# A change to a kernel

A Trainium2 kernel in Tile. Each change is traced through the code before it is run; then its result is given, and at the end why.

## The inputs

From the reference program:

~~~python
kernel_name = 'mk_seq_postln_d2_jaxref_r8_f2ff04'
~~~

The reference program's inputs, by name, type and shape:

~~~text
L0_attn_x: float32 [2, 1024, 128]
L0_attn_Wq: float32 [128, 128]
L0_attn_bq: float32 [128]
L0_attn_Wk: float32 [128, 128]
L0_attn_bk: float32 [128]
L0_attn_Wv: float32 [128, 1024]
L0_attn_bv: float32 [1024]
L0_attn_gamma: float32 [128]
L0_attn_beta: float32 [128]
L0_ffn_w1_w: float32 [512, 128]
L0_ffn_w1_s: float32 [512]
L0_ffn_w2_w: float32 [512, 128]
L0_ffn_w2_s: float32 [512]
L0_ffn_h1_w: float32 [512, 512]
L0_ffn_h1_s: float32 [512]
L0_ffn_h2_w: float32 [512, 512]
L0_ffn_h2_s: float32 [512]
L0_ffn_w3_w: float32 [128, 512]
L0_ffn_w3_s: float32 [128]
L1_attn_Wq: float32 [128, 128]
L1_attn_Wk: float32 [128, 128]
L1_attn_Wv: float32 [128, 128]
L1_attn_conv_q: float32 [128, 4]
L1_attn_conv_k: float32 [128, 4]
L1_attn_conv_v: float32 [128, 4]
L1_attn_Wb: float32 [128, 4]
L1_attn_fir_short: float32 [4, 32, 3]
L1_attn_fir_long: float32 [4, 32, 31]
L1_attn_Wg: float32 [128, 4]
L1_attn_bg: float32 [4]
L1_attn_Wl: float32 [128, 12]
L1_attn_bl: float32 [12]
L1_attn_log_temp: float32 [4]
L1_attn_rms_w: float32 [32]
L1_attn_Wo: float32 [128, 128]
L1_ffn_k0: bool [256, 512]
L1_ffn_k1: bool [512, 512]
L1_ffn_k2: bool [512, 128]
L1_ffn_s0: float32 []
L1_ffn_s1: float32 []
L1_ffn_s2: float32 []
~~~

## The kernel

This version passes the check below. Parts that the changes do not touch are left out, as marked.

~~~python
import bisect
import heapq
from contextlib import ExitStack
import concourse.bass as bass
import concourse.tile as tile
from concourse import mybir
from concourse._compat import with_exitstack
F32 = mybir.dt.float32
F32R = mybir.dt.float32r
U8 = mybir.dt.uint8
AF = mybir.ActivationFunctionType
ALU = mybir.AluOpType
AX = mybir.AxisListType
MARK = HOOK = None
RUN = {'dummies': True, 'target': 3733.1600, 'rewarm': False, 'switch': 48514.8000}
TURNS = 5
AHEAD = {
    "ffn0": {"00": 114.739, "01": 79.0168, "10": 93.113, "11": 16.0},
    "ffn0b": {"00": 28.2844, "01": 46.0158, "10": 3.8711, "11": -177.442},
    "ffn0c": {"00": 7.2297, "01": 25.7048, "10": -2.4362, "11": -60.4919},
    "ffn1": {"00": -191.539, "01": -121.481, "10": -24.0187, "11": 13.6298},
    "ffn1b": {"00": -284.165, "01": -22.3296, "10": -26.57, "11": -37.1254},
    "ffn1c": {"00": -256.6, "01": -72.7131, "10": -43.7013, "11": -63.3199},
    "l1T": {"00": 58.5553, "01": 22.3564, "10": -115.222, "11": -15.058},
    "l1fir": {"00": 17.0418, "01": -65.313, "10": -9.4956, "11": -94.8684},
    "l1gate": {"00": 17.4596, "01": 74.4737, "10": -71.5563, "11": -51.9871},
    "l1gram": {"00": 71.0216, "01": 57.0343, "10": -34.4912, "11": -131.985},
    "l1inv": {"00": 101.529, "01": 187.238, "10": 97.6443, "11": -28.7276},
    "l1out": {"00": 8.2038, "01": 36.0016, "10": -49.0412, "11": -16.0023},
    "l1prep": {"00": 54.5467, "01": 18.6949, "10": -147.8, "11": -271.429},
    "l1rms": {"00": 19.507, "01": -139.242, "10": 56.2064, "11": -6.9188},
    "l1scan": {"00": 163.921, "01": -154.275, "10": -73.3537, "11": 123.217},
    "l1v": {"00": -45.706, "01": -14.4063, "10": -35.6576, "11": -265.782},
    "l1wu": {"00": 79.4419, "01": -19.5293, "10": -135.414, "11": -46.8271},
    "norm_in": {"0": 132.526, "1": 94.3253},
    "pass1": {"0": -45.1577, "1": -30.2813, "2": -37.2483, "3": 95.0868, "4": 22.2969, "5": -1.3221, "6": 36.2671, "7": 34.121},
    "pass2": {"0": -76.6421, "1": -27.8145, "2": 96.4425, "3": 23.5257, "4": 37.498, "5": 101.764, "6": 71.2041, "7": 34.7045},
    "post": {"00": 115.214, "01": 91.5204, "10": 25.9715, "11": 449.774},
    "prep": {"": 90.1269},
    "stacks": {"00": 12.9701, "01": -34.2909, "10": 54.0568, "11": 10.2821},
    "stk": {"0": -41.2247, "1": -35.7513, "2": 76.077, "3": 65.1726, "4": -27.8862, "5": 37.4738, "6": -56.9189, "7": 103.575},
    "warm": {"": 115.175},
    "weights": {"": 146.31},
}
HALVES, RU = 1, 1
KW = 40
ZLO, CVG, XH, TR, FE = 0, 1, 1, 5, 1
O1, O2, O3, O4 = 0, 1, 1, 1
LEND = (4, 2)
PPB, LEAD, OFF, S1, S2 = 8, 16, 2, 3, 2
ATT_US = 0.01
NI = 26
TB = 4
FA0 = 1
EARLY = {"fa": 2, "la": 1}
BANKS = (1, 2, 1, 1)
XJ = {"0": 3, "l": 1, "1": 3}
PLAN = [
    [("0", 0), ("0", 1), ("0", 2), ("0", 3), ("1", 0), ("1", 1), ("1", 2), ("1", 3)],
    [("l", 0), ("l", 3)],
    [("l", 1)],
    [("l", 2)],
]
GROUPS = [(0, 0), (0, 1), (1, 0), (1, 1)]
C_GAMMA, C_BETA, C_BQK = 0, 1, 2
C_W1S, C_W2S, C_H1S, C_H2S, C_W3S = 4, 8, 12, 16, 20
C_CQ, C_CK, C_CV, C_FS, C_RMS, C_LT, C_GB, C_S0, C_S1, C_S2, C_M16, C_EV, C_OD, C_B3, C_ONE = 21, 25, 29, 33, 36, 37, 38, 39, 40, 41, 42, 43, 44, 45, 48
NSMALL = 50
M_LQ, M_LK, M_LV, M_LG, M_ID, M_QK0, M_QK1, M_WO = range(8)
LAT = {"PE": {"Activation": 197, "DVE": 196, "SP": 189}, "Activation": {"Activation": 153, "DVE": 131, "PE": 201, "Pool": 159, "SP": 134},
       "DVE": {"Activation": 128, "DVE": 127, "PE": 162, "Pool": 155, "SP": 120}, "Pool": {"Activation": 70, "DVE": 60, "PE": 182, "Pool": 88, "SP": 67},
       "SP": {"Activation": 910, "DVE": 950, "PE": 960, "Pool": 1500, "SP": 1200}}
TICK, WARM, FULL = 10240 / 3, 3060, (128, 128)
PAGE, FETCH = 256, 3600
DRAIN = 94
class Op:
    def __init__(self, ins, n):
        self.ins, self.n = ins, n
        self.preds, self.succ = {}, []
        self.table = None
        self.cols = self.occ = self.dur = self.data = self.load = self.lock = self.code = 0
        self.mode, self.dense, self.parts = None, False, [ins]
        self.e = "-"
        if ins is None:
            return
        self.e = str(ins.engine).split(".")[1]
        ap = lambda a: getattr(a, "bass_ap", None)
        self.src = [ap(a) for a in ins.ins if ap(a) is not None]
        self.dst = [ap(a) for a in ins.outs if ap(a) is not None]
        self.price()
    def price(self):
        i, kind = self.ins, type(self.ins).__name__
        def size(a):
            n = 1
            for _, c in list(a.ap)[1:]:
                n *= c
            return n
        def psum(a):
            return bass.MemoryType.PSUM in str(a.tensor.space)
        N = max(size(a) for a in self.src[:1] + self.dst)
        ptr = sum(size(a) == 1 for a in self.src[1:]) if N > 2 else 0
        e = self.e
        if e == "PE":
            n = size(self.src[0])
            full = not any(d in str(self.src[0].dtype) for d in ("float32r", "bfloat16"))
            self.mode = tuple(i.tile_size)
            self.load = min(107.0, self.mode[1] / 1.2)
            self.cols = 1.5 * n if i.is_transpose else 4 * n if full else n
            self.dense = self.mode == FULL and n == 512
            self.code = 2 if i.is_transpose or not full else 4
            if i.is_transpose:
                self.occ = max(109, n / 2.4 + 2)
            elif not full:
                self.occ = n / 2.4 + 16
            elif self.mode == (128, 32):
                self.occ = max(60, n / 0.6 + 40)
            elif self.mode == FULL:
                self.occ = max(214, n / 0.6 + 6)
            else:
                self.occ = max(78, n / 0.6 + 14) if self.mode == (32, 32) else 22
            self.dur = self.load + self.occ
            return
        if e == "SP":
            b = 4 * N * list(self.src[0].ap)[0][1]
            inside = not any(bass.MemoryType.DRAM in str(a.tensor.space) for a in self.src + self.dst)
            self.data = b / 360
            self.occ, self.dur = (560, 1275 + self.data) if inside else (400, 1100 + self.data)
            return
        if e == "Activation":
            t = (51 if psum(self.src[0]) else 93) + N / 1.2 + 93 * ptr
            f = str(getattr(i, "func", "")).split(".")[-1]
            self.table = {"Gelu": 1, "Exp": 0}.get(f)
        elif e == "DVE":
            t = {"InstBNStats": 69, "InstReciprocal": 150}.get(kind, 68) + N / (0.57 if kind == "InstStreamTranspose" else 0.96) + 61 * ptr
            sb = not any(map(psum, self.src + self.dst))
            if sb and kind in ("InstTensorScalarPtr", "InstTensorCopy", "InstMemset") and sum(size(a) > 1 for a in self.src) < 2:
                t -= N / 1.92
                self.lock = 2
            else:
                self.lock = int(sum(size(a) > 1 and not psum(a) for a in self.src) > 1)
        else:
            self.lock = 1 if kind == "InstMemset" else 2
            op = str(getattr(i, "op", ""))
            if kind == "InstMemset":
                t = 36 + N / 1.2
# ... lines 146 to 149 left out
            else:
                t = 765 if ptr == 2 and N == 128 else 175 + 0.97 * N + 75 * ptr
        self.occ = self.dur = t
class Plan:
    def __init__(self):
        self.tiles, self.turns, self.extra, self.marks, self.groups = {}, {}, [], [], []
    def pool(self, real, depth, late):
        plan = self
        class Pool:
            def tile(self, shape, dtype, name=None, tag=None, bufs=None):
                kw = {k: v for k, v in (("tag", tag), ("bufs", bufs)) if v is not None}
                t = real.tile(shape, dtype, name=name, **kw)
                key = (id(real), tag or name)
                h = t.tensor if hasattr(t, "tensor") else t
                n = plan.turns.setdefault(key, [])
                plan.tiles[h.name] = (key, len(n), bufs or depth, late)
                n.append(h.name)
                return t
        return Pool()
    def graph(self, instructions, early):
        ops = [Op(i, n) for n, i in enumerate(instructions) if str(i.engine).split(".")[1] in LAT and (len(i.ins) or len(i.outs)) and "Boundary" not in type(i).__name__]
        by = {o.ins.name: o for o in ops}
        state, users = {}, {}
        def edge(o, p, lat):
            if o is p:
                return
            old = o.preds.get(p)
            if old is None or lat is not None and lat > old:
                o.preds[p] = -1 if lat is None else lat
        def link(o, p, raw):
            if p.e == o.e and (o.e == "PE" or not raw) and o.e != "SP":
                edge(o, p, None)
            else:
                edge(o, p, LAT[p.e].get(o.e, 200))
        def box(a):
            shape = list(a.tensor.shape)
            if bass.MemoryType.DRAM in str(a.tensor.space):
                return 0, 1, a.offset, a.offset + sum(s * (c - 1) for s, c in list(a.ap)) + 1, None
            row = 1
            for s in shape[1:]:
                row *= s
            ap = list(a.ap)
            if a.dtype != a.tensor.dtype and "uint" in str(a.dtype) + str(a.tensor.dtype):
                return 0, 128, 0, row, None
            p0, f0 = divmod(a.offset, row)
            ext = sum(s * (c - 1) for s, c in ap[1:]) + 1
            big = max([(s, c) for s, c in ap[1:] if c > 1] or [(0, 1)])
            inner = ext - big[0] * (big[1] - 1)
            return p0, p0 + ap[0][1], f0, f0 + ext, (big[0], f0 % big[0], inner) if big[0] and inner < big[0] else None
        def meet(x, y):
            if x[0] >= y[1] or y[0] >= x[1] or x[2] >= y[3] or y[2] >= x[3]:
                return False
            if x[4] and y[4] and x[4][0] == y[4][0]:
                _, u, n = x[4]
                s, v, m = y[4]
                if u + n <= s and v + m <= s and (u + n <= v or v + m <= u):
                    return False
            return True
        released = {}
        def release(name):
            if name not in released:
                released[name] = list(dict.fromkeys(users.get(name, ())))
            return released[name]
        gone = None
        for o in ops:
            for a in o.src + o.dst:
                if a.tensor.name in self.tiles:
                    users.setdefault(a.tensor.name, []).append(o)
        for o in ops:
            for w, L in ((False, o.src), (True, o.dst)):
                for a in L:
                    name = a.tensor.name
# ... lines 222 to 228 left out
                    else:
                        edge(o, users[name][0], None)
                    ps = bass.MemoryType.PSUM in str(a.tensor.space)
                    if w:
                        if n >= bufs:
# ... lines 234 to 237 left out
                        elif late:
                            if gone is None:
                                gone = Op(None, o.n - 0.5)
                                for t, (k, _, _, _) in self.tiles.items():
                                    if k[0] in early:
                                        for p in release(t):
                                            edge(gone, p, 200)
# ... lines 245 to 271 left out
        for o in ops:
# ... lines 273 to 278 left out
            if h is not o:
                h.parts.append(o.ins)
        ops = [o for o in ops if head.get(o, o) is o]
        for o in ops:
            if o.mode in ((64, 32), FULL) and len(o.parts) > 1:
                o.occ, o.cols = o.occ * len(o.parts), o.cols * len(o.parts) * (1 if o.mode == FULL else 0.4)
                o.dur = o.load + o.occ
        for o in ops:
            o.code *= len(o.parts)
            for p, l in o.preds.items():
                p.succ.append((o, l))
        left = {o: len(o.preds) for o in ops}
        free = [o for o in ops if not o.preds]
        for o in free:
            for s, _ in o.succ:
                left[s] -= 1
                if not left[s]:
                    free.append(s)
        assert len(free) == len(ops)
        for o in reversed(free):
            o.cp = max([s.cp + (o.occ if l < 0 else o.dur + l) for s, l in o.succ] or [o.dur])
        self.ops, self.gone = ops, gone
    def back(self):
        ops = self.ops
        preds = {o: [] for o in ops}
        for o in ops:
            for s, l in o.succ:
                preds[s].append((o, (0.0 if l < 0 else o.dur + l) + s.occ - o.occ))
        left = {o: len(o.succ) for o in ops}
        est, start = dict.fromkeys(ops, 0.0), {}
        ready = {e: [] for e in list(LAT) + ["-"]}
        free = dict.fromkeys(ready, 0.0)
        num = {o: n for n, o in enumerate(sorted(ops, key=lambda o: o.n))}
        end = {o: self.start[o] + o.occ for o in ops}
        pend, times = [(0.0, num[o], o) for o in ops if not o.succ], [0.0]
        heapq.heapify(pend)
        while len(start) < len(ops):
            t = heapq.heappop(times)
            while times and times[0] <= t:
                heapq.heappop(times)
            again = True
            while again:
                again = False
                while pend and pend[0][0] <= t:
                    o = heapq.heappop(pend)[2]
                    heapq.heappush(ready[o.e], (-end[o], -num[o], o))
                for e, q in ready.items():
                    while free[e] <= t and q:
                        o = heapq.heappop(q)[2]
                        start[o], free[e] = t, t + o.occ
                        heapq.heappush(times, free[e])
                        for p, l in preds[o]:
                            est[p] = max(est[p], t + l)
                            left[p] -= 1
                            if not left[p]:
                                heapq.heappush(pend, (est[p], -num[p], p))
                                heapq.heappush(times, max(t, est[p]))
                                again = again or est[p] <= t
        return {o: -(start[o] + o.occ) for o in ops}
    def run(self, rank, switch=0, dummies=False, target=0, rewarm=False, least=-1):
        ops = self.ops
        left = {o: len(o.preds) for o in ops}
        est, start, done = dict.fromkeys(ops, 0.0), {}, set()
        ready = {e: {} for e in list(LAT) + ["-"]}
        pend, times = [], [0.0]
        free, cnt, order = dict.fromkeys(ready, 0.0), {}, {e: [] for e in ready}
        table, idle, gone_at, queue = 0, 0, None, 0
        mode, end = None, 0.0
        recent, busy = [], 0
        hold = {"DVE": (0.0, 0), "Pool": (0.0, 0)}
        left_in, next_at = PAGE, FETCH
        todo = sum(o.e == "PE" for o in ops)
        def count(t, o, cols):
            j = int(t // TICK)
            f = min(1.0, ((j + 1) * TICK - t) / max(o, 1))
            cnt[j] = cnt.get(j, 0) + cols * f
            cnt[j + 1] = cnt.get(j + 1, 0) + cols * (1 - f)
            recent.append((t, cols))
        def mature(t):
            while pend and pend[0][0] <= t:
                o = heapq.heappop(pend)[2]
                heapq.heappush(ready[o.e].setdefault(o.mode, []), (rank(o), o.n, o))
        for o in ops:
            if not o.preds:
                pend.append((0.0, o.n, o))
        heapq.heapify(pend)
        while len(done) < len(ops):
            t = heapq.heappop(times)
            while times and times[0] <= t:
                heapq.heappop(times)
            mature(t)
            for e, qs in ready.items():
                while free[e] <= t:
                    o, x = None, 1
                    late = next_at - t if e == "PE" else 0
                    best = [(q[0][0] + (switch if k != mode and e == "PE" else 0)
                             + (1e9 if late > 300 and q[0][2].code > left_in - (12 if q[0][2].code > 4 else 0) else 0), q[0][1], k)
                            for k, q in qs.items() if q]
                    if e == "PE":
                        j = int(t // TICK)
                        warm = cnt.get(j - 1, 0) >= least
                        x = 1 if warm else 2
                        while recent and recent[0][0] < t - TICK + 100:
                            busy -= recent.pop(0)[1]
                        wait = best and min(best)[0] > 5e8
                        idler = dummies and warm and todo and gone_at is not None and t > gone_at + 2000
                        if idler and wait and late > 400 and left_in > 2:
                            order[e].append(FULL)
                            idle += 1
                            end = max(t + 107, end + (DRAIN + 107 if mode != FULL else 0)) + 216
                            mode, left_in = FULL, left_in - 2
                            free[e] = end - 107
                            count(end - 216, 216, 512)
# ... lines 392 to 394 left out
                        if busy < target and (warm or rewarm) and not wait:
# ... lines 396 to 398 left out
                            elif not best and idler:
                                small = mode == (32, 32)
                                order[e].append((32, 32) if small else FULL)
                                idle += 1
                                load, cols = (27, 512) if small else (107, 512)
                                end = max(t + load, end + (DRAIN + 107 if mode not in (FULL, (32, 32)) else 0)) + 216
                                mode = (32, 32) if small else FULL
                                left_in -= 8 if small else 2
                                if left_in < 0:
                                    end = max(end, next_at + 216)
                                    left_in, next_at = left_in + PAGE, end - 216 + FETCH
                                free[e] = end - load
# ... lines 411 to 474 left out
        self.order, self.start, self.idle = order, start, idle
        return max(start[o] + o.dur for o in ops)
@with_exitstack
def body(ctx: ExitStack, tc: tile.TileContext, A, out, dbg=None):
    nc = tc.nc
    PS = bass.MemoryType.PSUM
    plan, early, alive = Plan(), set(), []
    NG = len(GROUPS)
    def mark(label):
        plan.marks.append((len(nc.cur_bb.bb.instructions), label))
        if MARK:
            MARK(nc, label)
    def pool(name, bufs=1, space=None, stack=ctx, **kw):
        if space is not None:
            kw["space"] = space
        real = stack.enter_context(tc.tile_pool(name=name, bufs=bufs, **kw))
        if stack is not ctx:
            early.add(id(real))
        alive.append(real)
        return plan.pool(real, bufs, "reuse_waits" in kw)
    const = pool("const")
    dram = pool("dram", 1, bass.MemoryType.DRAM)
# ... lines 497 to 500 left out
    def ffn_bufs(nm, banks, stack, wb=3, **kw):
        F = Work()
        F.nm = "f" + nm
        F.wb = wb
        F.ps = [pool(f"psf{nm}", banks, PS, stack, **kw)]
        F.big = pool(f"big{nm}", 1, None, stack, **kw)
        return F
    def l1_bufs(nm, banks, stack, tb=4, **kw):
        L = Work()
        L.nm = "l" + nm
        L.tb = tb
        L.ps = [pool(f"psl{nm}", banks, PS, stack, **kw)]
        L.p = pool(f"l1p{nm}", 1, None, stack, **kw)
        return L
    def bcast(ap, n):
        return ap.unsqueeze(len(ap.shape)).to_broadcast(list(ap.shape) + [n])
    def bank(F, shape):
        F.turn += 1
        return F.ps[F.turn % len(F.ps)].tile(shape, F32, tag="ps", name="ps")
    small = const.tile([128, NSMALL], F32, name="small")
    mats = const.tile([128, 5, 128], F32, name="mats")
    masks = const.tile([128, 96], F32, name="masks")
    ident = mats[:, M_ID, :]
    mhalf = const.tile([128, 16], F32, name="mhalf")
    nc.gpsimd.memset(mhalf, -0.5)
    rest = const.tile([128, 512], mybir.dt.bfloat16, name="rest")
    nc.vector.memset(rest, 1.0)
    wg = const.tile([128, 3, 128], F32, name="wg")
    bqk = const.tile([128, 5], F32, name="bqk")
    biasv = const.tile([128, 128], F32, name="biasv")
    wo = const.tile([128, 128], F32, name="wo")
    w1h = const.tile([128, 4], F32, name="w1h")
    w12 = const.tile([128, 4], F32, name="w12")
    cvh = const.tile([128, 12], F32, name="cvh")
    gsc = const.tile([128, 2], F32, name="gsc")
    s01 = const.tile([128, 2], F32, name="s01")
    eye16 = const.tile([128, 16, 16], F32, name="eye16")
    wc = const.tile([128, 3, 4, 128], F32, name="wc") if CVG < NG else None
    wd = dram.tile([14, 128, 2, 4, 128], F32R, name="wd")
    def sc(i, n=1):
        return small[:, i:i + n]
    FA = ffn_bufs("a", FA0, ctx)
    LA = l1_bufs("a", 1, ctx, TB)
    actx = ctx.enter_context(ExitStack())
    AT = Work()
# ... lines 546 to 553 left out
    def prep_stacks(g):
        q = stk.tile([128, 1024], F32R, name=f"q{g}")
        ks = [stk.tile([128, 1024], F32R, name=f"k{g}{e}") for e in range(2)]
        for e in range(2):
            if g:
                nc.gpsimd.tensor_scalar(ks[e], sc(C_ONE + e).to_broadcast([128, 1024]), 1.0, 0.0, ALU.mult, ALU.add)
            else:
                nc.scalar.copy(ks[e][96:128], small[96:128, C_ONE + e:C_ONE + e + 1].to_broadcast([32, 1024]))
        (nc.gpsimd if g else nc.vector).memset(q[96:128, :].bitcast(F32), 0.0)
        qk_stacks.append((q, ks))
        if g < RU:
            d = LA.p.tile([128, 2, 512], F32R, tag=("kq", "ak")[g], name=f"d{g}")
            nc.gpsimd.memset((d if g else d[96:128]).bitcast(F32), 0.0)
            diffs.append(d)
    def prep_vas():
        for g in range(3):
            va = stk.tile([128, 8, 4, 32], F32, name=f"va{g}")
            nc.gpsimd.memset(va, 0.0)
            nc.gpsimd.memset(va[:, :, :, 16:17], 1.0)
            vas.append(va)
    wtmp = FA.big.tile([128, 3, 128], F32, tag="ahi", name="wtmp", bufs=2)
    ws = FA.big.tile([128, 3, 96], F32, tag="alo", name="ws", bufs=2)
    ws2 = FA.big.tile([128, 3, 96], F32, tag="alo", name="ws2", bufs=2)
    def prep_qk():
        mark("prep")
        nc.vector.tensor_scalar(wg[:, 0:2, :], wtmp[:, 0:2, :], sc(C_GAMMA), None, ALU.mult)
        nc.vector.tensor_scalar(ws2, ws, sc(C_GAMMA), None, ALU.mult)
        pb = bank(AT, [128, 5])
        nc.tensor.matmul(pb[:, 0:1], wtmp[:, 0, :], sc(C_BETA), start=True, stop=True)
        nc.tensor.matmul(pb[:, 1:2], wtmp[:, 1, :], sc(C_BETA), start=True, stop=True)
        for n in range(3):
            nc.tensor.matmul(pb[0:96, 2 + n:3 + n], ws[:, n, :], sc(C_BETA), start=True, stop=True)
        nc.vector.tensor_tensor(bqk[:, 0:2], pb[:, 0:2], sc(C_BQK, 2), ALU.add)
        nc.vector.tensor_tensor(bqk[0:96, 2:5], pb[0:96, 2:5], small[0:96, C_B3:C_B3 + 3], ALU.add)
    xd = LA.p.tile([128, 512], F32, tag="xT", name="xd")
# ... lines 589 to 604 left out
    def prep_v():
        mark("prep")
        wv = FA.big.tile([128, 1024], F32, tag="ahi", name="wv", bufs=2)
        nc.sync.dma_start(out=wv, in_=A["wv"])
        bv = FA.big.tile([1, 1024], F32, tag="alo", name="bv", bufs=2)
        nc.sync.dma_start(out=bv, in_=A["bv"])
        nc.sync.dma_start(out=masks, in_=A["masks"])
        wv8 = sm.tile([128, 128], F32, name="wv8", bufs=1)
        nc.vector.tensor_reduce(wv8, wv.rearrange("p (c i) -> p c i", i=8), AX.X, ALU.add)
        bv8 = sm.tile([1, 128], F32, name="bv8", bufs=1)
        nc.vector.tensor_reduce(bv8, bv.rearrange("p (c i) -> p c i", i=8), AX.X, ALU.add)
        nc.vector.tensor_scalar(wg[:, 2, :], wv8, sc(C_GAMMA), None, ALU.mult)
        betar = sm.tile([128, 128], F32, name="betar", bufs=1)
        nc.gpsimd.tensor_copy(betar, sc(C_BETA).to_broadcast([128, 128]))
        ones1 = sm.tile([1, 128], F32, name="ones1", bufs=1)
# ... lines 620 to 622 left out
    def prep_bv(betar, wv8, ones1, bv8):
        mark("prep")
        pb2 = bank(AT, [128, 128])
        nc.tensor.matmul(pb2, betar, wv8, start=True, stop=False)
        nc.tensor.matmul(pb2, ones1, bv8, start=False, stop=True)
        nc.scalar.copy(biasv, pb2)
    def prep_rest():
        mark("weights")
        for c in range(11):
            raw = FA.big.tile([128, 512], F32, tag="u", name="raw", bufs=2)
            nc.sync.dma_start(out=raw, in_=A["wf"][c])
            w = FA.big.tile([128, 2, 4, 128], F32R, tag="w", name="w", bufs=FA.wb)
# ... lines 635 to 644 left out
        sg = sm.tile([128, 2], F32, name="sg", bufs=1)
# ... lines 646 to 650 left out
        sg2 = sm.tile([128, 2], F32, name="sg2", bufs=1)
# ... lines 652 to 654 left out
        if wc is not None:
            nc.sync.dma_start(out=wc, in_=A["cw"].to_broadcast([128, 1536]).rearrange("p (w t c) -> p w t c", w=3, t=4))
            half = FA.big.tile([128, 3, 128], F32, tag="u", name="half", bufs=2)
# ... lines 658 to 660 left out
        ku4 = FA.big.tile([128, 7, 128], mybir.dt.uint32, tag="alo", name="ku4", bufs=2)
        nc.sync.dma_start(out=ku4, in_=A["kb"])
        ku = ku4.bitcast(U8)
        for c in range(3):
            w = FA.big.tile([128, 2, 4, 128], F32R, tag="w", name="w", bufs=FA.wb)
            for i in range(2):
# ... lines 667 to 672 left out
                else:
                    ka = FA.big.tile([128, 4, 128], F32, tag="u", name="ka", bufs=2)
                    nc.gpsimd.tensor_scalar(ka, ku[:, 0, :].rearrange("p (k n) -> p k n", k=4), 2.0, 0.0, ALU.mult, ALU.add)
                    kb = FA.big.tile([128, 4, 128], F32, tag="u", name="kb", bufs=2)
# ... lines 677 to 679 left out
    def ln(F, y, o, nt, eng=None):
        st = sm.tile([128, nt, 6], F32, tag=f"st{F.nm}{nt}", name="st")
        mv = sm.tile([128, nt, 2], F32, tag=f"mv{F.nm}{nt}", name="mv")
# ... lines 683 to 686 left out
        r = sm.tile([128, nt], F32, tag=f"r{F.nm}{nt}", name="r")
        nc.gpsimd.tensor_scalar(r, mv[:, :, 1], 1e-5, None, ALU.add)
        nc.gpsimd.tensor_tensor(r, r, mhalf[:, :nt], ALU.pow)
        if eng and O1:
            nb = sm.tile([128, nt], F32, tag=f"nb{F.nm}{nt}", name="nb")
# ... lines 692 to 695 left out
        for i in range(nt):
            (eng or nc.gpsimd).tensor_scalar(o[:, i, :], y[:, i, :], mv[:, i, 0:1], r[:, i:i + 1], ALU.subtract, ALU.mult)
    def to_feat(F, src):
        p = bank(F, [128, 512])
        for i in range(4):
            nc.tensor.transpose(p[:, i * 128:(i + 1) * 128], src[:, i, :], ident)
        return p
    xhTs, hls = {}, {}
    def norm_in(b):
        mark(f"norm_in:{b}")
        xt = xp.tile([128, 8, 128], F32, tag="hi" if XH else "xt", name="xt")
        xv = A["x"][b].rearrange("(u r) d -> u r d", r=8)
        for i in range(2):
            nc.sync.dma_start(out=xt[:, 4 * i:4 * i + 4, :], in_=xv[:, 4 * i:4 * i + 4, :])
            if b == 0 and i == 0:
                nc.sync.dma_start(out=small, in_=A["small"])
                nc.sync.dma_start(out=ws, in_=A["ws"])
                nc.sync.dma_start(out=wtmp, in_=A["mats"][:, 5:8, :])
                nc.sync.dma_start(out=ident, in_=A["mats"][:, M_ID, :])
        if b == 0:
            nc.sync.dma_start(out=mats[:, 0:M_ID, :], in_=A["mats"][:, 0:M_ID, :])
        xhT = xp.tile([128, 1024], F32, tag="xhT", name="xhT")
        xhTs[b] = xhT
        for i in range(2):
            xi = xt[:, 4 * i:4 * i + 4, :]
            ln(AT, xi, xi, 4, None if b else nc.vector)
        yield
        mark(f"norm_in:{b}")
        for i in range(2):
            p = to_feat(AT, xt[:, 4 * i:4 * i + 4, :])
            nc.scalar.copy(xhT[:, i * 512:(i + 1) * 512], p)
        if b == 0:
            nc.vector.tensor_tensor(xd, xhT[:, 0:512], xhT[:, 512:1024], ALU.subtract)
    def proj(gi):
# ... lines 730 to 732 left out
        hi = xp.tile([128, 1024], F32R, tag="hi", name="hi")
        lo = xp.tile([128, 1024], F32R, tag="lo", name="lo")
# ... lines 735 to 741 left out
        if gi == 0 and RU > 1:
            d = LA.p.tile([128, 2, 512], F32R, tag="kv", name="hl")
# ... lines 744 to 748 left out
    hld = []
    def values(gi):
        b, _ = GROUPS[gi]
        mark(f"stacks:{b}0")
        for i in range(2):
            p = bank(AT, [128, 4, 128])
            for t in range(4):
                nc.tensor.matmul(p[:, t, :], xhTs[b][:, (4 * i + t) * 128:(4 * i + t + 1) * 128], wg[:, 2, :], start=True, stop=True)
            for hg in range(2):
                hs = slice(64 * hg, 64 * hg + 64)
                nc.vector.tensor_tensor(vas[(gi + hg) % 3][:, 4 * i:4 * i + 4, :, 0:16], p[:, :, hs].rearrange("p t (h d) -> p t h d", d=16),
                                        biasv[:, hs].rearrange("p (h d) -> p h d", d=16).unsqueeze(1).to_broadcast([128, 4, 4, 16]), ALU.add)
# ... lines 761 to 777 left out
    def pass1(u):
        q, ks = qk_stacks[u % 3]
        nh = 2 if u < HALVES else 1
        m2 = sm.tile([128, nh, 2, 8 // nh], F32, tag=f"m2{nh}", name="m2")
        mp = sm.tile([128, 8, 2, 2], F32, tag="mp", name="mp")
        for s in range(8):
            h, k = divmod(s, 8 // nh)
            for e in range(2):
                for i in range(2):
# ... lines 787 to 792 left out
                    elif i == 0:
                        r = LA.p.tile([128, 512], F32, tag="tmp", name="r", bufs=LA.tb)
# ... lines 795 to 806 left out
            mr = sm.tile([2 * n, 128], F32R, tag=f"mr{nh}", name="mr")
# ... lines 808 to 811 left out
    def pass2(u):
# ... lines 813 to 816 left out
        pv = psv.tile([128, 512], F32, tag="pv", name="pv")
        pend, n2 = None, 0
        nh = 2 if u < HALVES else 1
        for h, t in [(h, t) for h in range(nh) for t in range(9)]:
            now = []
            if t < 8:
                for i in ((0, 1) if nh == 1 else (h,)):
                    for e in range(2):
                        mark(f"pass2:{u}")
                        s2 = bank(FA, [128, 512]) if u < LEND[1] and n2 % 3 == 2 else ps2.tile([128, 512], F32, tag="s2", name="s2")
                        n2 += 1
                        nc.tensor.matmul(s2, ks[e][:, t * 128:(t + 1) * 128], q[:, i * 512:(i + 1) * 512], start=True, stop=True)
                        p = pp.tile([128, 512], F32, tag="p", name="p")
# ... lines 830 to 838 left out
        pvs = xp.tile([128, 512], F32, tag="pvs", name="pvs", bufs=2)
        nc.scalar.copy(pvs, pv)
        post_attn(u, pvs)
    def post_attn(u, pvs):
# ... lines 843 to 845 left out
        if pr == 0:
            xs[gi] = keep.tile([128, 4, 128], F32, name=f"x{gi}")
            nc.sync.dma_start(out=xs[gi], in_=A["x"][b, 512 * hg:512 * hg + 512, :].rearrange("(h u) d -> u h d", u=128))
        x1 = xs[gi][:, 2 * pr:2 * pr + 2, :]
        y = xp.tile([128, 2, 128], F32, tag="y", name="y", bufs=2)
# ... lines 851 to 854 left out
        rec = sm.tile([128, 4, 2, 2], F32, tag="rec", name="rec")
# ... lines 856 to 860 left out
    def mm3(p, whi, wlo, ahi, alo, nk):
        pr = ((whi, ahi), (whi, alo)) if ZLO else ((whi, ahi), (wlo, ahi), (whi, alo))
        for k in range(nk):
            for n, (w, a) in enumerate(pr):
                nc.tensor.matmul(p, w(k), a(k), start=(k == 0 and n == 0), stop=(k == nk - 1 and n == len(pr) - 1))
    def wload(F, c):
        w = F.big.tile([128, 2, 4, 128], F32R, tag="w", name="w", bufs=F.wb)
        nc.sync.dma_start(out=w.bitcast(F32), in_=wd[c].bitcast(F32))
        return w
    def t512(F, tag, dt=F32, bufs=2):
        return F.big.tile([128, 512], dt, tag=tag, name=tag, bufs=bufs)
    def t2048(F, tag):
        return F.big.tile([128, 4, 512], F32R, tag=tag, name=tag, bufs=2)
    def lo_part(m, lo, src, hi):
        (nc.gpsimd, nc.vector)[m % 2].tensor_tensor(lo, src, hi.bitcast(F32), ALU.subtract)
    def ffn0(F, gi, late):
# ... lines 877 to 898 left out
        for c0, cs in ((2, C_H1S), (6, C_H2S)):
# ... lines 900 to 904 left out
            else:
                z = F.big.tile([128, 4, 512], F32, tag="alo", name="z", bufs=2)
# ... lines 907 to 933 left out
    def back(F, p, scale, res, late):
        o = t512(F, "u")
        nc.scalar.activation(o, p, AF.Identity, scale=scale)
        q = bank(F, [128, 4, 128])
        for i in range(4):
            nc.tensor.transpose(q[:, i, :], o[:, i * 128:(i + 1) * 128], ident)
        resln(F, t512(F, "u"), q, res, late)
    def resln(F, y, q, res, late):
        y = y.rearrange("p (h d) -> p h d", d=128)
        nc.vector.tensor_tensor(y, q, res, ALU.add)
        ln(F, y, res, 4, nc.vector if late else nc.gpsimd)
    prev = {}
    def together(r):
        plan.groups.append([i.ins.name for i in r])
        return r
    def diag(p, lhsT, rhs):
        r = []
        for h in range(4):
            hs = slice(32 * h, 32 * h + 32)
            r.append(nc.tensor.matmul(p(hs), lhsT(hs), rhs(hs), start=True, stop=True, tile_position=(32 * h, 32 * h)))
        return together(r)
    def flat(ap):
        return ap.rearrange("p n g -> p (n g)")
    def l1_attn(L, gi, late):
        b, hg = GROUPS[gi]
        x2 = xs[gi]
        first = hg == 0
        pb = prev.get(b)
        side = nc.vector if late else nc.gpsimd
        def tmp(name, shape=(128, 512)):
            return L.p.tile(list(shape), F32, tag="tmp", name=name, bufs=L.tb)
        def own(tag, shape, bufs=1):
            return L.p.tile(list(shape), F32, tag=tag, name=tag, bufs=bufs)
        def own_sm(shape, tag):
            return sm.tile(shape, F32, tag=L.nm + tag, name=tag)
        def halo(tag, shape):
            return keep.tile(list(shape), F32, name=f"{tag}{gi}")
        def m(label):
            mark(f"{label}:{b}{hg}")
# ... lines 973 to 984 left out
        hx = None
        if first:
            hx = halo("hx", (128, 3))
            nc.gpsimd.tensor_copy(hx, xTh[:, 512:515])
        def conv(w, mi):
            p = bank(L, [128, 512])
            if gi >= CVG:
# ... lines 992 to 995 left out
                return th, p
            nc.tensor.matmul(p, mats[:, mi, :], xT, start=True, stop=True)
            pj = own("pj", (128, 515), 2)
            nc.gpsimd.memset(pj[:, 0:3], 0.0)
# ... lines 1000 to 1009 left out
            return th, a
        def norm(src, n):
            sq = tmp("sq", C3)
            nc.scalar.activation(sq, src, AF.Square)
            ss = own_sm([128, 16], f"ss{n}")
            nc.vector.tensor_reduce(ss, sq, AX.X, ALU.add)
            nc.gpsimd.tensor_scalar(ss, ss, 1e-6, None, ALU.add)
            r = own_sm([128, 16], f"r{n}")
            nc.gpsimd.tensor_tensor(r, ss, mhalf, ALU.pow)
            return r, ss
        def as3(ap):
            return ap.rearrange("p (n c) -> p n c", c=32)
# ... lines 1022 to 1032 left out
        p = bank(L, [128, 512])
        nc.tensor.matmul(p, mats[:, M_LG, :], xT, start=True, stop=True)
        zg = tmp("zg")
        nc.scalar.activation(zg, p, AF.Identity, scale=gsc[:, 0:1], bias=gsc[:, 1:2])
# ... lines 1037 to 1051 left out
        gm = own_sm([128, 16], "gm")
        nc.vector.tensor_reduce(gm, gC[:, :, 2:5], AX.X, ALU.max)
        ge = own_sm([128, 16, 3], "ge")
        nc.gpsimd.tensor_tensor(ge, gC[:, :, 2:5], bcast(gm, 3), ALU.subtract)
# ... lines 1056 to 1078 left out
        def inverse():
# ... lines 1080 to 1096 left out
            tt = own("tt", C3)
            for e, src, dst in ((side, nm, tt), (nc.gpsimd, nm.rearrange("p i k -> p k i"), nB)):
                xn = tmp("xn", C3)
                for i, c in ((0, C_EV), (16, C_OD)):
                    if late and O3:
                        nc.scalar.activation(xn[:, :, i:i + 16], src, AF.Identity, scale=sc(c))
                    else:
                        e.tensor_scalar(xn[:, :, i:i + 16], src, sc(c), 0.0, ALU.mult, ALU.add)
                nc.vector.transpose(flat(dst).rearrange("p (b e) -> p e b", e=16), xn)
            yield 4.0
            return nB, tt
        def values_():
            m("l1v")
            th, a = conv(2, M_LV)
            vT = own("v", (128, 514))
            if first:
                nc.gpsimd.memset(vT[:, 0:2], 0.0)
            else:
# ... lines 1115 to 1118 left out
            vC = own("vC", (128, 17, 32))
            if first:
                nc.gpsimd.memset(vC[:, 0, :], 0.0)
            else:
# ... lines 1123 to 1131 left out
        def fir_long():
# ... lines 1133 to 1140 left out
            for d in range(32):
                if d % 4 == 0:
                    toep = own(("nm", "pr")[d // 4 % 2], (128, 2, 4, 32)) if tpool is None or gi not in (1, 3) else tpool.tile([128, 2, 4, 32], F32, tag="toep", name="toep", bufs=TR)
                    nc.sync.dma_start(out=toep, in_=A["toep"][d // 4])
                for h in range(4):
                    g, e = divmod(h, 2)
                    s = slice(64 * e, 64 * e + 64)
                    row.append(nc.tensor.matmul(pf[32 * h:32 * h + 32, d, :], toep[s, g, d % 4, :], v2[g][s, :, d],
                                                start=True, stop=True, tile_position=(64 * e, 32 * h)))
                if d % 4 == 3:
                    together(row)
# ... lines 1152 to 1225 left out
        for n in range(16):
            diag(lambda s: p[s, n, :], lambda s: kC[s, n, :], lambda s: u[s, n, :])
        bb = own("an", C3)
        nc.scalar.copy(bb, p)
        qm = own("kv", (128, 16, 64))
        for i in range(2):
# ... lines 1232 to 1238 left out
        def attn_u():
            m("l1out")
            po = bank(L, [128, 16, 32])
            first = None
            for n in range(16):
                row = []
                for h in range(4):
                    s = slice(32 * h, 32 * h + 32)
                    row.append(nc.tensor.matmul(po[s, n, :], ak[s, n, 0:32], u[s, n, :], start=(n == 0), stop=late and n == 15,
                                                tile_position=(32 * h, 32 * h), skip_group_check=True))
                together(row)
                if first is None:
                    first = row[0]
                else:
                    plan.extra.append((row[0].ins.name, first.ins.name))
            return po
        if late:
# ... lines 1256 to 1260 left out
        sa = own("tt", (128, 17, 32))
        if first:
            nc.gpsimd.memset(sa[:, 0, :], 0.0)
        else:
            nc.gpsimd.tensor_copy(sa[:, 0, :], pb["S"])
        def spread(g):
            for h in range(4):
                s = slice(32 * h, 32 * h + 32)
                nc.scalar.copy(steps[g % 2][s, :, s], qm[s, 4 * g:4 * g + 4, 32:64])
        for n in range(16):
            p = bank(L, [128, 32])
            if late:
                if n % 4 == 0:
                    for g in (0, 1) if n == 0 else (n // 4 + 1,) if n < 12 else ():
                        spread(g)
                nc.tensor.matmul(p, steps[n // 4 % 2][:, n % 4, :], sa[:, n, :], start=True, stop=True)
            else:
                diag(lambda s: p[s, :], lambda s: qm[s, n, 32:64], lambda s: sa[s, n, :])
            nc.vector.tensor_tensor(sa[:, n + 1, :], p, bb[:, n, :], ALU.add)
            if n % 4 == 3:
                yield 3.5
# ... lines 1282 to 1292 left out
        else:
            for n in range(16):
                row = []
                for h in range(4):
                    s = slice(32 * h, 32 * h + 32)
                    row.append(nc.tensor.matmul(po[s, n, :], qm[s, n, 0:32], sa[s, n, :], start=False, stop=True,
                                                tile_position=(32 * h, 32 * h), skip_group_check=True))
                together(row)
        oC = tmp("oC", C3)
# ... lines 1302 to 1315 left out
        for i in range(4):
            nc.tensor.matmul(q[:, i, :], oT[:, i * 128:(i + 1) * 128], wo, start=True, stop=True)
        resln(L, tmp("y"), q, x2, late)
        prev[b] = {"x": hx, "v": hv, "vC": hvC, "S": hS}
        yield 8.0
    def mm2(p, w, ahi, alo, nk):
        for k in range(nk):
            nc.tensor.matmul(p, w(k), ahi(k), start=(k == 0), stop=False)
            nc.tensor.matmul(p, w(k), alo(k), start=False, stop=(k == nk - 1))
    def ffn1(F, gi, late):
        b, hg = GROUPS[gi]
        x3 = xs[gi]
        mark(f"ffn1:{b}{hg}")
        px = to_feat(F, x3)
        xhi, xlo = t2048(F, "ahi")[:, 0, :], t2048(F, "alo")[:, 0, :]
        nc.scalar.activation(xhi, px, AF.Identity, scale=s01[:, 0:1])
        nc.vector.scalar_tensor_tensor(xlo, px, s01[:, 0:1], xhi.bitcast(F32), ALU.mult, ALU.subtract)
        ws = [wload(F, 11)]
        hi, lo = t2048(F, "ahi"), t2048(F, "alo")
        def relu(hi, lo, p):
            nc.scalar.activation(hi, p, AF.Relu)
            nc.vector.scalar_tensor_tensor(lo, p, 0.0, hi.bitcast(F32), ALU.max, ALU.subtract)
        for m in range(4):
            p = bank(F, [128, 512])
            mm2(p, lambda k: ws[0][:, 0, m, :], lambda k: xhi, lambda k: xlo, 1)
            relu(hi[:, m, :], lo[:, m, :], p)
            yield 1.2
            mark(f"ffn1:{b}{hg}")
        mark(f"ffn1b:{b}{hg}")
        nhi, nlo = t2048(F, "ahi"), t2048(F, "alo")
        ws += [wload(F, 12), wload(F, 13)]
        for m in range(4):
            w = ws[(m + 1) // 2][:, (m + 1) % 2]
            p = bank(F, [128, 512])
            mm2(p, lambda k: w[:, k, :], lambda k: hi[:, k, :], lambda k: lo[:, k, :], 4)
            relu(nhi[:, m, :], nlo[:, m, :], p)
            yield 2.5
            mark(f"ffn1b:{b}{hg}")
        mark(f"ffn1c:{b}{hg}")
        p = bank(F, [128, 512])
        w = ws[2][:, 1]
        mm2(p, lambda k: w[:, k, :], lambda k: nhi[:, k, :], lambda k: nlo[:, k, :], 4)
        back(F, p, s01[:, 1:2], x3, late)
        nc.sync.dma_start(out=out[b, 512 * hg:512 * hg + 512, :].rearrange("(h u) d -> u h d", u=128), in_=x3)
        yield 8.0
    xs = {}
    tpool = None
    NU = 2 * NG
    def front():
        mark("warm")
        wp = psv.tile([128, 512], F32, tag="pv", name="wp")
        for n in range(KW):
            nc.tensor.matmul(wp, rest[:, 0:128], rest, start=True, stop=True)
        ni = norm_in(0)
        next(ni)
        prep_stacks(0)
        prep_qk()
        next(ni, None)
        first_stacks()
        proj(0)
        prep_stacks(1)
        pv = prep_v()
        prep_stacks(2)
        prep_vas()
        prep_rest()
        ni = norm_in(1)
        for u in range(NU):
            g = (u + 1) // 2
            for n, _ in enumerate(pass1(u)):
                yield
                if n == LEAD + OFF and u + 1 < NU:
                    if u % 2:
                        if u == 3:
                            next(ni, None)
                        proj(g)
                    stacks(u + 1)
                if u == 0 and n == 18:
                    prep_bv(*pv)
                if n == (22 if u == 0 else 2) and u % 4 == 0:
                    values(u // 2)
                if u == 2 and n == NI:
                    next(ni)
    ready = set()
    def att():
        one = front()
        for n in range(32):
            next(one)
        for n in range(LEAD):
            next(one)
        for u in range(NU):
            for n, _ in enumerate(pass2(u)):
                next(one, None)
                yield ATT_US
            if u % 2:
                ready.add(("a", u // 2))
    def jobs(bufs, todo, extra=None):
        for n, (kind, gi) in enumerate(todo):
            if extra and n == XJ[kind]:
                bufs.ps += extra
            need = {"0": ("a", gi), "l": ("f", gi), "1": ("l", gi)}[kind]
            while need not in ready or (kind == "l" and GROUPS[gi][1] and ("l", GROUPS.index((GROUPS[gi][0], 0))) not in ready):
                yield None
            yield from {"0": ffn0, "l": l1_attn, "1": ffn1}[kind](bufs, gi, n >= EARLY.get(bufs.nm, 0))
            if kind in "0l":
                ready.add(({"0": "f", "l": "l"}[kind], gi))
    for _ in att():
        pass
    actx.close()
    if TR:
        tpool = pool("toepp", 1, None, ctx, reuse_waits="tile")
    pools = [LA] + [l1_bufs(nm, n, ctx, TB, reuse_waits="tile") for nm, n in (("b", BANKS[0]), ("c", BANKS[1]))]
    extra = [[pool(f"ps{F.nm}{i}", 1, PS, ctx, reuse_waits="tile") for i in range(n)] for F, n in ((FA, BANKS[2]), (LA, BANKS[3]))]
    idle = pool("idle", 1, PS, ctx, reuse_waits="tile")
    streams = [jobs(FA, PLAN[0], extra[0])] + [jobs(L, p, None if n else extra[1]) for n, (L, p) in enumerate(zip(pools, PLAN[1:]))]
    while streams:
        for st in list(streams):
            for c in st:
                if c is None:
                    break
            else:
                streams.remove(st)
    plan.graph(nc.cur_bb.bb.instructions, early)
    if HOOK:
        HOOK(plan)
    base = {o: -o.cp for o in plan.ops}
    for _ in range(TURNS):
        plan.run(base.get)
        base = plan.back()
    at = [n for n, _ in plan.marks]
    bonus = {}
    def rank(o):
        if o not in bonus:
            part, _, g = plan.marks[max(0, bisect.bisect_right(at, o.n) - 1)][1].partition(":")
            bonus[o] = 1000.0 * AHEAD[part][g]
        return base[o] - bonus[o]
    plan.run(rank, least=WARM, **RUN)
    mark("idle")
    order = plan.order["PE"]
    if plan.idle:
        ip = idle.tile([128, 512], F32, name="ip")
        for n, o in enumerate(order):
            if o == FULL:
                order[n] = Op(nc.tensor.matmul(ip, rest[:, 0:128], rest, start=True, stop=True).ins, 0)
            elif isinstance(o, tuple):
                row = diag(lambda s: ip[s, :], lambda s: rest[s, 0:32], lambda s: rest[s, :])
                order[n] = Op(row[0].ins, 0)
                order[n].parts = [r.ins for r in row]
    for L in plan.order.values():
        L = [i for o in L if o.ins is not None for i in o.parts]
        for a, b in zip(L, L[1:]):
            tc.add_manual_dep(b, a.name, mybir.DependencyInfo(mybir.DependencyClass.NoSync, mybir.DependencyReason.DATA), reason="order")
def layout(inputs):
    import numpy as np
    f = {k: np.ascontiguousarray(v) for k, v in inputs.items()}
    d = {}
    d["x"] = f["L0_attn_x"]
    s = np.zeros((128, NSMALL), np.float32)
    for c, k in ((C_GAMMA, "gamma"), (C_BETA, "beta")):
        s[:, c] = f["L0_attn_" + k]
    wqk = []
    for g in range(2):
        c = slice(64 * g, 64 * g + 64)
        s[:, C_BQK + g] = np.concatenate([f["L0_attn_bq"][c], f["L0_attn_bk"][c]])
        wqk.append(np.concatenate([f["L0_attn_Wq"][:, c], f["L0_attn_Wk"][:, c]], axis=1))
    for c, k in ((C_W1S, "w1_s"), (C_W2S, "w2_s"), (C_H1S, "h1_s"), (C_H2S, "h2_s")):
        s[:, c:c + 4] = f["L0_ffn_" + k].reshape(4, 128).T
    s[:, C_W3S] = f["L0_ffn_w3_s"]
    for c, k in ((C_CQ, "conv_q"), (C_CK, "conv_k"), (C_CV, "conv_v")):
        s[:, c:c + 4] = f["L1_attn_" + k]
    d["cw"] = np.stack([f["L1_attn_conv_" + k].T for k in "qkv"]).reshape(1, 1536).copy()
    s[:, C_FS:C_FS + 3] = f["L1_attn_fir_short"].reshape(128, 3)
    s[:, C_RMS] = np.tile(f["L1_attn_rms_w"], 4)
    bl = f["L1_attn_bl"].reshape(4, 3)
    mg = np.zeros((128, 128), np.float32)
    for h in range(4):
        s[32 * h + 2:32 * h + 5, C_LT] = f["L1_attn_log_temp"][h]
        s[32 * h + 1, C_GB] = f["L1_attn_bg"][h]
        s[32 * h + 2:32 * h + 5, C_GB] = bl[h]
        mg[:, 32 * h] = f["L1_attn_Wb"][:, h]
        mg[:, 32 * h + 1] = f["L1_attn_Wg"][:, h]
        mg[:, 32 * h + 2:32 * h + 5] = f["L1_attn_Wl"][:, 3 * h:3 * h + 3]
    for c, k in ((C_S0, "s0"), (C_S1, "s1"), (C_S2, "s2")):
        s[:, c] = f["L1_ffn_" + k]
    for e in range(2):
# ... lines 1500 to 1503 left out
    d["small"] = s
    m = [f["L1_attn_Wq"], f["L1_attn_Wk"], f["L1_attn_Wv"], mg, np.eye(128, dtype=np.float32)] + wqk + [f["L1_attn_Wo"]]
    d["mats"] = np.ascontiguousarray(np.stack(m, axis=1))
    bq, bk, wq, wk = (f["L0_attn_" + k] for k in ("bq", "bk", "Wq", "Wk"))
# ... lines 1508 to 1520 left out
    mk[:, 0:32] = np.tile(np.triu(np.ones((32, 32), np.float32)), (4, 1))
    mk[:, 32:64] = np.tile(np.eye(32, dtype=np.float32), (4, 1))
    d["masks"] = mk
    d["eye16"] = np.tile(np.eye(16, dtype=np.float32), (128, 1, 1))
# ... lines 1525 to 1543 left out
def kernel(**inputs):
    import concourse.bacc as _bacc
    from concourse.bass_utils import run_bass_kernel_spmd as _run
    arrays = layout(inputs)
    nc = _bacc.Bacc("TRN2", target_bir_lowering=False, num_devices=1)
    A = {k: nc.dram_tensor(k, a.shape, mybir.dt.from_np(a.dtype), kind="ExternalInput").ap() for k, a in arrays.items()}
    out = nc.dram_tensor("out", (2, 1024, 128), F32, kind="ExternalOutput").ap()
    with tile.TileContext(nc, schedule_with_timeline_sim=True) as tc:
        body(tc, A, out)
    r = _run(nc, [arrays], core_ids=[0])
    return r.results[0]["out"]
~~~

## The check

Each version is built for the chip and then run in the instruction-level simulator with its race detector on. The run must end, and the outputs must be finite and agree with the reference within bounds. A version can fail by a data race, a semaphore race, a deadlock, NaN or inf, wrong values, a read of memory that it has not written, or a refusal by the build. The simulator fills memory that was never written with NaN and refuses most reads of bytes that still belong to an earlier tile. Tile gives a tile its slot at its first write; tiles of one tag take their slots in the order in which the code first writes them, while other ready work may be reordered; a deadlock over slots is found when the kernel is built.

## Change 1, to the kernel above

~~~diff
--- before.py
+++ after.py
@@ -43,7 +43,7 @@
     "weights": {"": 146.31},
 }
 HALVES, RU = 1, 1
-KW = 40
+KW, KS = 40, 28
 ZLO, CVG, XH, TR, FE = 0, 1, 1, 5, 1
 O1, O2, O3, O4 = 0, 1, 1, 1
 LEND = (4, 2)
@@ -1358,7 +1358,7 @@
         back(F, p, s01[:, 1:2], x3, late)
         nc.sync.dma_start(out=out[b, 512 * hg:512 * hg + 512, :].rearrange("(h u) d -> u h d", u=128), in_=x3)
         yield 8.0
-    xs = {}
+    xs, spare = {}, []
     tpool = None
     NU = 2 * NG
     def front():
@@ -1366,6 +1366,7 @@
         wp = psv.tile([128, 512], F32, tag="pv", name="wp")
         for n in range(KW):
             nc.tensor.matmul(wp, rest[:, 0:128], rest, start=True, stop=True)
+        spare.extend(nc.tensor.matmul(wp, rest[:, 0:128], rest, start=True, stop=True).ins for n in range(KS))
         ni = norm_in(0)
         next(ni)
         prep_stacks(0)
@@ -1434,7 +1435,8 @@
                     break
             else:
                 streams.remove(st)
-    plan.graph(nc.cur_bb.bb.instructions, early)
+    names = {i.name for i in spare}
+    plan.graph([i for i in nc.cur_bb.bb.instructions if i.name not in names], early)
     if HOOK:
         HOOK(plan)
     base = {o: -o.cp for o in plan.ops}
@@ -1451,6 +1453,19 @@
     plan.run(rank, least=WARM, **RUN)
     mark("idle")
     order = plan.order["PE"]
+    first = next(n for n, o in enumerate(order) if isinstance(o, Op) and o.mode == (128, 32))
+    gaps, t = [], 0
+    for n, o in enumerate(order[:first]):
+        gap = plan.start[o] - t
+        if n and gap > 300 and t > 15000:
+            gaps.append((n, int(gap / 225) + 1))
+        t = plan.start[o] + o.occ
+    put = {}
+    for n, k in gaps:
+        put[n] = min(k, KS - sum(put.values()))
+    put[1] = KS - sum(put.values())
+    for n in sorted(put, reverse=True):
+        order[n:n] = [Op(spare.pop(), 0) for _ in range(put[n])]
     if plan.idle:
         ip = idle.tile([128, 512], F32, name="ip")
         for n, o in enumerate(order):
~~~

### Trace

1. The diff, hunk by hunk.
 - Constants: `KS = 28` is added beside `KW = 40`.
 - `xs, spare = {}, []`: an empty list is added.
 - `front`: 28 more matmuls `rest[:, 0:128]` x `rest` into `wp` (pool `psv`, tag "pv", one bank of 512 fp32), traced after the 40 warm ones. Their instructions go into `spare`.
 - `plan.graph(...)`: the 28 are filtered out by name before planning.
 - After `plan.run`: gaps in the PE order before the first (128, 32) op are found, and the spares are inserted there, the rest at index 1. The final loop turns the PE order into manual dependencies.

2. Operands of the added matmuls. `rest` is [128, 512] bf16, written by `nc.vector.memset(rest, 1.0)` before `front`. `rest[:, 0:128]` is 128 x 128, and the output is 512 fp32 columns, which is 2 KiB. The Trainium skill's PSUM page allows one matmul at most one bank, and this fills exactly one. Each has `start=True, stop=True`, so none accumulates onto old data. Closed by the same line's shapes and flags.

3. The filter and the marks. `Op` objects are made from the filtered list, with `n` from its `enumerate`. `plan.marks` holds `len(nc.cur_bb.bb.instructions)` of the unfiltered list, so after the spares every `o.n` is 28 too small against `at`. Could this break an index? `bisect_right(at, o.n) - 1` is clamped by `max(0, ...)`, so the label may only be an earlier one, and every label marked before `plan.run(rank, ...)` has its key in `AHEAD`. The result is a different bonus, hence a different order among ops that the graph leaves free. The graph's own edges are unaffected. This is a matter of speed.

4. `first` and the gap scan. Mode (128, 32) has its own price in `Op.price`. `va` is `[128, 8, 4, 32]`, so the value matmuls of `pass2` have K = 128 and M = 32; their line is left out. The scan runs over `order[:first]` and reads `plan.start[o]`. Might an entry be a tuple with no start? Idle tuples need `idler`, which needs `gone_at is not None`, and `gone` comes with the late pools after the attention. Before the first value matmul there is none on the printed branches. Closed.

5. The bank. `wp` and the later `pv` of `pass2` share tag "pv" in `psv`; the depth is left out. Suppose it is 1. Does a spare issued late hold up `pv`, which must wait for the release of `wp` by all its accessors? All spares are inserted at indices below `first`, hence before the first value matmul. The release can come before `pv`'s first write, so the slot itself makes no circle.

6. The distribution. For each gap above 300 ns after 15000 ns, `k = int(gap / 225) + 1`, so k is at least int(301 / 225) + 1 = 2. `put[n] = min(k, KS - sum)`. Then `put[1] = KS - sum(put.values())`. With no gaps, `put[1] = 28`. With gaps of 2, 3 and 5, `put[1] = 18`. The total is 28 in each case; index 1 cannot be a gap, as `t > 15000` excludes it so early.

7. The order inside one batch. `order[n:n] = [Op(spare.pop(), 0) for _ in range(put[n])]`. `pop()` takes the last element. With `put[1] = 28` the batch is S27, S26, ..., S0. With gaps, the largest index is served first: for k = 2 it receives S27 then S26, and index 1 gets S17, S16, ..., S0 if 18 are left. Every batch of two or more is therefore in the reverse of the traced order.

8. What orders the spares besides the manual list? They are real instructions traced into `wp`: W0 ... W39, then S0 ... S27, every one writing all 128 partitions and all 512 columns. The per-instruction hook records RAW, WAR and WAW through the tile's access history. The full overlap makes S0 depend on W39, S1 on S0, and so on to S27. Removing them from `plan.graph` removes them only from the kernel's own model, not from that history. Is such an edge perhaps dropped between two TensorE writes? They get queue order without a semaphore, but the order must still bind the scheduler, or a `start=False` matmul could be placed before its `start=True` one. The kernel's own `link` agrees: for `p.e == o.e` with PE it calls `edge(o, p, None)`, an order edge with no latency.

9. The manual edges. `for a, b in zip(L, L[1:])` calls `tc.add_manual_dep(b, a.name, ...)`, so each b comes after its a. Take no gaps, and the first warm matmul W0 as `order[0]` (`run` is partly left out). L begins W0, S27, S26, ..., S0, W1, ... . The pair (S27, S26) makes S26 wait for S27. The history makes S27 wait for S26. That is a cycle of two instructions.

10. The middle and last trips. The pair (S0, W1) makes W1 wait for S0, while the history has W1 -> W2 -> ... -> W39 -> S0. This is a second circle, independent of the reversal, whenever `put[1]` is above 0 and a warm matmul follows there. If gaps used up all 28, a first batch of at least 2 would still contain a reversed pair such as (S27, S26). Thus no value of the gaps avoids a cycle.

11. Does the existing idle insertion show that late-traced matmuls may be moved forward safely? Those write `ip`, a tile of their own, and are created while the order list is walked, so their traced order and their list order are the same: I0, I1, I2. No history edge points from an older instruction's tile to them. The spares differ in both respects: they share `wp` with W0 ... W39, and they are taken from the end. The existing pattern gives no cover here.

12. Values and races. If the builder kept no edge between fully overlapping PE writes, the spares would only fill `wp` with unread numbers, and TensorE matmuls complete in program order by the Trainium skill's TensorE page. Nothing reads `wp` on a printed line. No race or wrong value would then follow.

13. Weighing. The first fault met is the circle between recorded write order on `wp` and the manual list, present for every gap count and found while the schedule is built. The remaining doubt is whether the builder keeps a same-engine write-after-write edge for PE, which the kernel's `link` supports. The forecast is that scheduling stops in a deadlock.

Verdict before the run: it deadlocks (chance of passing: 21 in 100).

### Result

The version deadlocked.

~~~text
DeadlockException: Deadlock detected!
Tile bv_312 (needed by I-313, InstDMACopy from kernel.py::610) is waiting for a slot of tag 'alo' of pool 'biga' (bufs=2); all of that tag's slots are held by ws2_117, ws_116.
If the tiles on a line above must be live at the same time, raise bufs= for their tag or give some of them another tag.
  line 1566, in kernel: with tile.TileContext(nc, schedule_with_timeline_sim=True) as tc:
~~~

## Trying a fix

Steps 9 and 10 found it: reversed spares, and spares ahead of W1, contradict the recorded writes of `wp`. PE stops, so readers of `ws_116` and `ws2_117` never finish and `bv_312` gets no `alo` slot. Repair: traced order in chosen places; step 3's shifted marks are realigned too.

~~~diff
--- before.py
+++ after.py
@@ -1359,5 +1359,5 @@
         nc.sync.dma_start(out=out[b, 512 * hg:512 * hg + 512, :].rearrange("(h u) d -> u h d", u=128), in_=x3)
         yield 8.0
-    xs, spare = {}, []
+    xs, spare, fill = {}, [], []
     tpool = None
     NU = 2 * NG
@@ -1365,7 +1365,6 @@
         mark("warm")
         wp = psv.tile([128, 512], F32, tag="pv", name="wp")
-        for n in range(KW):
-            nc.tensor.matmul(wp, rest[:, 0:128], rest, start=True, stop=True)
-        spare.extend(nc.tensor.matmul(wp, rest[:, 0:128], rest, start=True, stop=True).ins for n in range(KS))
+        fill.extend(nc.tensor.matmul(wp, rest[:, 0:128], rest, start=True, stop=True).ins for n in range(KW + KS))
+        spare.extend(fill[KW:])
         ni = norm_in(0)
         next(ni)
@@ -1444,5 +1443,5 @@
         plan.run(base.get)
         base = plan.back()
-    at = [n for n, _ in plan.marks]
+    at = [n - (0 if label == "warm" else len(spare)) for n, label in plan.marks]
     bonus = {}
     def rank(o):
@@ -1467,4 +1466,8 @@
     for n in sorted(put, reverse=True):
         order[n:n] = [Op(spare.pop(), 0) for _ in range(put[n])]
+    names, turn = {i.name for i in fill}, iter(fill)
+    for o in order:
+        if isinstance(o, Op) and o.ins is not None and o.ins.name in names:
+            o.parts = [next(turn) for _ in o.parts]
     if plan.idle:
         ip = idle.tile([128, 512], F32, name="ip")
~~~

All 68 matmuls into `wp` are identical, so their places in the PE list can be refilled in traced order; manual edges and recorded writes then agree for any gaps. Every place still precedes the first value matmul, so `pv` can take its slot. No tile is added, and the realigned marks give back the former ranks. The remaining risk is a left-out merge of matmuls, which the refill by `parts` should follow, or a second hidden circle. Chance of passing: 87 in 100.

The patched version passed the check.

The run confirms that 68 writes to `wp` listed in traced order build and pass; the patched version was not run on a chip. It cures the fault and gives up nothing: every place that `put` chose stays filled. The realigned marks were not tested alone and are not proven. The cause says "readers" of `ws2_117` stop with PE; no printed line reads `ws2`, so that is likely only. That the first `(128, 32)` op is the value matmul which first writes `pv` rests on lines of `pass2` that are left out.

## Why change 1 failed

The rule that decides the case comes from the code: a manual order from `tc.add_manual_dep(b, a.name, ...)` must not oppose a dependency that the builder has recorded, here the order of fully overlapping writes to one tile. The message names no such pair and shows only the starved slots; the repair fits the rule.

The kernel before the change had no spares, and its idle matmuls are traced in list order into `ip`.

On a chip. The build stops while the instructions are being ordered, so no program exists and nothing reaches a chip.

The trace in hindsight. The forecast was right. Steps 7 to 10 decided it: the reversed batch and the batch at index 1, each against the write history of `wp`. The result likely settles the doubt of steps 8 and 13 in favour of a binding order between PE writes to one tile; the message shows only the starved 'alo' slots, which the trace did not foresee. Which of the two circles stopped the build first is not run separately; the patched version has neither. Step 9 took W0 as `order[0]` although `run` is partly left out, and step 5 supposed a depth of 1 for `psv`. Step 11 said too much with "No history edge": the idle matmuls read `rest`, so an edge from its older memset leads to them; it does not oppose their place in the list.

To carry over. When traced instructions are placed by hand in an engine's order list, compare their list order, within each batch and against the other instructions, with the recorded dependencies, such as the traced order of overlapping writes to the same tile. A slot deadlock on another tag may be only the consequence of such a circle.
